# A change to a kernel

A Trainium2 kernel in raw Bass. Each change is traced through the code before it is run; then its result is given, and at the end why.

## The inputs

From the reference program:

~~~python
kernel_name = 'mk_seq_postln_d1_jaxref_r8_eb6085'
_drawn_inputs = setup_inputs
def setup_inputs(seed: int=0):
    np.random.seed(seed)
    _w = jnp.asarray
    def _L0_attn_setup():
        import jax, jax.numpy as jnp
        import numpy as np
        MAX_DIST = 8
        GUIDANCE_WEIGHT = 0.4
        EPS_MAG = 1e-06
        EPS_COS = 1e-08
        EPS_WSUM = 1e-08
        key = jax.random.key(seed)
        k1, k2 = jax.random.split(key)
        embeddings = jax.random.normal(k1, (4, 256, 128), dtype=jnp.float32)
        guidance_trajectories = jax.random.normal(k2, (64, 128), dtype=jnp.float32)
        return {'embeddings': embeddings, 'guidance_trajectories': guidance_trajectories}
    _L0_attn_in = _L0_attn_setup()
    def _L0_ffn_setup():
        import jax, jax.numpy as jnp
        import numpy as np
        B, S, D, F, E = (4, 256, 128, 512, 8)
        LN_EPS = 1e-05
        key = jax.random.key(seed)
        ks = jax.random.split(key, 6)
        sc = 0.02
        return {'x': jax.random.normal(ks[0], (B, S, D), dtype=jnp.float32), 'Wr': jax.random.normal(ks[1], (D, E), dtype=jnp.float32) * sc, 'br': jnp.zeros((E,), jnp.float32), 'ln_g': jnp.ones((D,), jnp.float32), 'ln_b': jnp.zeros((D,), jnp.float32), 'W1': jax.random.normal(ks[2], (E, D, F), dtype=jnp.float32) * sc, 'b1': jnp.zeros((E, F), jnp.float32), 'W2': jax.random.normal(ks[3], (E, F, D), dtype=jnp.float32) * sc, 'b2': jnp.zeros((E, D), jnp.float32)}
    _L0_ffn_in = _L0_ffn_setup()
    _d = {'L0_attn_embeddings': _L0_attn_in['embeddings'], 'L0_attn_guidance_trajectories': _L0_attn_in['guidance_trajectories'], 'L0_ffn_Wr': _L0_ffn_in['Wr'], 'L0_ffn_br': _L0_ffn_in['br'], 'L0_ffn_ln_g': _L0_ffn_in['ln_g'], 'L0_ffn_ln_b': _L0_ffn_in['ln_b'], 'L0_ffn_W1': _L0_ffn_in['W1'], 'L0_ffn_b1': _L0_ffn_in['b1'], 'L0_ffn_W2': _L0_ffn_in['W2'], 'L0_ffn_b2': _L0_ffn_in['b2']}
    _x0 = _d['L0_attn_embeddings']
    _d['L0_attn_embeddings'] = jax.random.normal(jax.random.fold_in(jax.random.key(seed), 1), (16, 256, 128), dtype=_x0.dtype)
    del _x0
    return _d
def setup_inputs(seed=0):
    import zlib
    import numpy as np
    out = dict(_drawn_inputs(seed))
    spreads = {'L0_ffn_br': (0.0, 0.376),
     'L0_ffn_ln_g': (1.0, 0.6),
     'L0_ffn_ln_b': (0.0, 0.8),
     'L0_ffn_b1': (0.0, 0.8),
     'L0_ffn_b2': (0.0, 0.463)}
    factors = {'L0_ffn_Wr': 2.717, 'L0_ffn_W1': 4.831, 'L0_ffn_W2': 3.854}
    for name, (base, spread) in spreads.items():
        noise = np.random.default_rng([zlib.crc32(name.encode()), seed]).standard_normal(out[name].shape)
        drawn = base * np.exp(spread * noise) if base else spread * noise
        out[name] = jnp.asarray(drawn.astype(out[name].dtype))
    for name, factor in factors.items():
        out[name] = (out[name] * factor).astype(out[name].dtype)
    return out
~~~

## The kernel

This version passes the check below. Parts that the changes do not touch are left out, as marked.

~~~python
from contextlib import ExitStack
import numpy as np
import concourse.bass as bass
from concourse import mybir
F32 = mybir.dt.float32
F16 = mybir.dt.float16
BF16 = mybir.dt.bfloat16
I32 = mybir.dt.int32
ALU = mybir.AluOpType
ACT = mybir.ActivationFunctionType
AX = mybir.AxisListType
P = 128
B, S, D = 16, 256, 128
T = B * S
E, FF = 8, 512
FC = FF // P
G = 64
W = 8
NT = 4
NU = T // (NT * P)
REG = T + P
PADROW = E * REG
NB = (T + E * (P - 1)) // P
ROW = D + 4
UN = 8
GR = 2
NB1, U1 = 16, 6
NB2 = NB - NB1
READ_1, TABLE_1, READ_2, TABLE_2 = 1, 8, 9, 18
LN_EPS = 1e-5
EPS_MAG, EPS_COS, EPS_WSUM, GUIDE = 1e-6, 1e-8, 1e-8, 0.4
POW2_MASK = 0x7F800000
ROOT_MAGIC = 0x5F3759DF
C_BAND = 0
C_ID = C_BAND + 4 * P
C_LT = C_ID + P
C_REG = C_LT + P
C_REV = C_REG + E
C_BLK = C_REV + E
C_TOK = C_BLK + NB
C_EID = C_TOK + NU * NT
C_N = C_EID + 1
def constants():
    c = np.zeros((P, C_N), np.float32)
    for s in range(1, S):
        w = min(s, W)
        for j in range(w):
            i = s - w + j
            v = np.float32(0.1) + np.float32(0.9) * np.float32(j) / np.float32(max(w - 1, 1)) if w > 1 else 0.1
            c[i // 2, C_BAND + (2 * (i % 2) + s % 2) * P + s // 2] = v
    c[:, C_ID:C_ID + P] = np.eye(P)
    c[:, C_LT:C_LT + P] = np.triu(np.ones((P, P)), 1)
    c[:, C_REG:C_REG + E] = np.arange(E) * REG
    c[:, C_REV:C_REV + E] = E - np.arange(E)
    c[:, C_BLK:C_BLK + NB] = np.arange(NB)
    p = np.arange(P)
    for u in range(NU):
        for k in range(NT):
            c[:, C_TOK + u * NT + k] = (2 * u + k // 2) * S + 2 * p + k % 2
    c[:, C_EID] = np.where((p % 32 < E) & (p < 96), p % 32, -1)
    return c
def build(nc, x, guide, wr, br, ln_g, ln_b, w1, b1, w2, b2, cst, rows, out):
    with ExitStack() as ctx:
        def sb(name, shape, dt=F32):
            return ctx.enter_context(nc.sbuf_tensor(name, shape, dt))
        def sem(name):
            return ctx.enter_context(nc.semaphore(name))
        bank = [ctx.enter_context(nc.psum_tensor(f"bank{i}", [P, 512], F32)) for i in range(8)]
        C = sb("C", [P, C_N])
        lt16 = sb("lt16", [P, P], BF16)
        ones16 = sb("ones16", [P, P], BF16)
        ones = sb("ones", [P, P])
# ... lines 73 to 99 left out
        X = sb("X", [P, B, 2, D])
        XN = sb("XN", [P, B, D])
        Dd = [sb(f"Dd{i}", [P, 2, 2, D]) for i in range(3)]
        sq = sb("sq", [P, NT, D])
        N = [sb(f"N{i}", [P, NT, D]) for i in range(2)]
        V = [sb(f"V{i}", [P, NT, D + 1]) for i in range(3)]
        nT = sb("nT", [P, NT * P])
        ET = [sb(f"ET{i}", [G, NT * P]) for i in range(2)]
# ... lines 108 to 117 left out
        Y = [sb(f"Y{i}", [P, NT, D]) for i in range(2)]
        bn = sb("bn", [P, NT, 6])
        mv = [sb(f"mv{i}", [P, NT, 2]) for i in range(2)]
        R = [sb(f"R{i}", [P, NT, ROW]) for i in range(NU)]
# ... lines 122 to 129 left out
        place = [sb(f"place{i}", [P, NT], I32) for i in range(NU)]
        full = sb("full", [P, E])
        used_end = sb("used_end", [P, E + 1])
        used = sb("used", [P, E])
        first = sb("first", [P, E + 1])
        cend2 = sb("cend2", [P, E])
        nblk = sb("nblk", [P, E])
        nblk_i = sb("nblk_i", [P, E], I32)
        pl = sb("pl", [P, NT, E])
        cnt = sb("cnt", [P, E])
        cend = sb("cend", [P, E])
        jump = sb("jump", [P, E])
        past = sb("past", [P, NB, E])
        past2 = sb("past2", [P, NB, E])
        blk = sb("blk", [P, 3, NB])
        blk_e = sb("blk_e", [P, 4 * (-(-NB // 4))], I32)
        blk_row = sb("blk_row", [P, 4 * (-(-NB // 4))], I32)
        pad_row = sb("pad_row", [P, E], I32)
        sel16 = sb("sel16", [96, NB], BF16)
        padt = sb("padt", [P, ROW])
        XRs = sb("XR", [P, UN, ROW])
        XR = [XRs[:, i, :] for i in range(UN)]
# ... lines 152 to 165 left out
        OUT = [sb(f"OUT{i}", [P, D]) for i in range(UN)]
        ld = {n: sem("ld_" + n) for n in ("cst", "guide", "small", "x0", "x1", "x2", "x3", "w1", "w2", "bias", "gb")}
        names = ("zeroed diff sumsq rmag vars rstd tokens mags tanh scales wsum zi ss q counts esum slots kept carried "
                 "sum_place y_half bns aggrs lgs lmax mag firsts rmax equal both most scaling rooting n np nT_ps nT_sb sims_ps ET "
                 "infl_ps V traj_ps y x1c x1 xT_ps xT_sb logits_ps shifted exped onehot rank_ps placed "
                 "counted guide_sq guide_norm guided guideT_ps guideT split_hi split_lo sums sums_ps sums_read gains roots_in roots scales_w "
                 "bias_hi bias_rest tot_ps tabled split_w1 pads_ready").split()
        s = {n: sem(n) for n in names}
        scattered = [sem(f"scattered{i}") for i in range(4)]
        padded = sem("padded")
        every = {n: sem("every_" + n) for n in "token xs xh xl hl z xT_ps xt h_ps hh y_ps z0 bn mv sd rec shift out".split()}
        row_loaded = [sem(f"row_loaded{i}") for i in range(UN)]
        stored = [sem(f"stored{i}") for i in range(UN)]
# ... lines 179 to 181 left out
        infl_ps, traj_ps, xT_ps, log_ps = [bank[2], bank[3]], [bank[4], bank[5]], bank[6], bank[7]
        sums_ps = bank[2][:, 320:336]
        rank_ps = bank[7][:, 340:340 + NT * E]
        def tile_of(banks, k):
            return banks[k // 2][:, (k % 2) * (D + 1):(k % 2 + 1) * (D + 1)]
        def pair(b):
            return b[:, 0:2 * (D + 1)].rearrange("p (k d) -> p k d", k=2)
        block = ctx.enter_context(nc.Block())
        MAG, INV, CN, MT, Q, ZI, WI, SS, RV, VP, WR = range(11)
        def after(eng, signal, count):
            if not isinstance(count, int) or count > 0:
                eng.wait_ge(signal, count)
        def steps(stages):
            hi = max(lead for lead, _ in stages)
            lo = min(lead for lead, _ in stages)
            for b in range(-hi, NB - lo):
                for lead, f in stages:
                    if 0 <= b + lead < NB:
                        f(lambda d, turn=(b + lead) // UN: turn + d, (b + lead) % UN)
        def blocks(turn, k):
            return turn * UN + k + 1
        def members(count, k):
            n = count(0) * UN + k
            return n % GR + 1 if n % GR == GR - 1 or n == NB - 1 else 0
        def group(count, k):
            return (count(0) * UN + k) // GR + 1
        def pads(eng, first, n):
            at = [eng.alloc_register(f"pad_row{first + e}") for e in range(n)]
            eng.load(at, pad_row[0:1, first:first + n])
            for e in range(n):
                r = eng.snap(at[e], min_val=0, max_val=PADROW - P)
                eng.dma_start(rows[bass.ds(r, P), :], padt[:, :]).then_inc(padded, 16)
        @block.sync
        def _(sp):
# ... lines 216 to 219 left out
            def next_rows(b0, b1, which):
                if b1 < B:
                    sp.dma_start(XN[:, b0:b1, :], nv[b0 * P:b1 * P, :].rearrange("(b p) d -> p b d", p=P)).then_inc(ld[which], 16)
                else:
                    sp.dma_start(XN[:, b0:B - 1, :], nv[b0 * P:(B - 1) * P, :].rearrange("(b p) d -> p b d", p=P)).then_inc(ld[which], 16)
                    sp.dma_start(XN[0:P - 1, B - 1, :], nv[(B - 1) * P:B * P - 1, :]).then_inc(ld[which], 16)
                    sp.dma_start(XN[P - 1:P, B - 1, :], nxt[T - 1:T, :]).then_inc(ld[which], 16)
# ... lines 227 to 233 left out
            sp.dma_start(Wr[:, :], wr).then_inc(ld["small"], 16)
            sp.dma_start(brb[:, :], br.rearrange("(a e) -> a e", a=1).to_broadcast([P, E])).then_inc(ld["small"], 16)
            sp.dma_start(gb[:, 0:1], ln_g.rearrange("(d a) -> d a", a=1)).then_inc(ld["gb"], 16)
            sp.dma_start(gb[:, 1:2], ln_b.rearrange("(d a) -> d a", a=1)).then_inc(ld["gb"], 16)
# ... lines 238 to 241 left out
            sp.dma_start(W2[:, :, :, :], w2.rearrange("e (c p) d -> p e c d", p=P)).then_inc(ld["w2"], 16)
            sp.wait_ge(s["pads_ready"], 1)
            sp.dma_start(rows[PADROW:PADROW + P, :], padt[:, :]).then_inc(padded, 16)
            sp.wait_ge(s["tabled"], TABLE_1)
            for i in range(U1 // 2):
                sp.wait_ge(scattered[i], 16 * NT * 2)
            held_row = [sp.alloc_register(f"row{i}") for i in range(2 * UN)]
            row = {}
            def load_rows(first):
                n, half = min(UN, NB - first), first // UN % 2 * UN
                sp.load(held_row[half:half + n], blk_row[0:1, first:first + n])
                for j in range(n):
                    row[first + j] = sp.snap(held_row[half + j], min_val=0, max_val=PADROW)
            def load(count, k):
                after(sp, every["z0"], blocks(count(-1), k))
                after(sp, every["token"], group(lambda d: count(d - 1), k))
                sp.dma_start(XR[k], rows[bass.ds(row[count(0) * UN + k], P), :]).then_inc(row_loaded[k], 16)
            load_rows(0)
            load_rows(UN)
            for b in range(NB):
                if b == UN:
                    sp.wait_ge(s["tabled"], READ_2)
                    pads(sp, 0, E // 2)
                    pads(sp, E // 2, E // 2)
                if b == NB1:
                    sp.wait_ge(s["tabled"], TABLE_2)
                    sp.wait_ge(padded, 16 * (E + 1))
                    sp.wait_ge(scattered[3], 16 * NT * 2)
                    load_rows(NB1)
                if b > NB1 and b % UN == UN // 2 and b + UN // 2 < NB:
                    load_rows(b + UN // 2)
                load(lambda d, turn=b // UN: turn + d, b % UN)
            for k in range(UN):
                sp.wait_ge(stored[k], 16 * (NB // UN + (k < NB % UN)))
        @block.gpsimd
        def _(pool):
            pool.memset(bias[:, :], 0.0)
            pool.memset(carry[:, :], 0.0)
            pool.memset(carry16[:, :], 0.0)
            pool.memset(padt[:, :], 0.0)
            pool.memset(sums[:, :], 0.0)
            pool.memset(used_end[:, 0:1], 0.0)
            pool.memset(first[:, E:E + 1], float(PADROW))
            pool.memset(epsc[:, :], LN_EPS)
            pool.memset(tiny[:, :], 1e-36)
            pool.memset(half[:, :], -0.5)
            for i in range(NU):
                pool.memset(R[i][:, :, D + 3:D + 4], 0.0)
            pool.memset(ones[:, :], 1.0)
            pool.memset(ones16[:, :], 1.0)
            pool.memset(gdz[:, D:D + 1], 1.0).then_inc(s["zeroed"], 1)
            pool.wait_ge(s["zeroed"], 1)
            pool.memset(padt[:, D + 2:D + 3].bitcast(I32), T).then_inc(s["pads_ready"], 1)
            def mag_roots(u):
                pool.wait_ge(s["sumsq"], u + 1)
                if u >= 2:
                    pool.wait_ge(s["mags"], u - 1)
                pool.tensor_tensor(rmag[u % 2][:, :], guarded[:, :], half[:, :], ALU.pow).then_inc(s["rmag"], 1)
            def std_roots(u):
                pool.wait_ge(s["vars"], u + 1)
                pool.tensor_tensor(rstd[u % 2][:, :, :], vars_[u % 2][:, :, :], half[:, :].unsqueeze(1).to_broadcast([P, 2, NT]), ALU.pow).then_inc(s["rstd"], 1)
            def tokens():
                for u in range(NU):
                    a = pool.tensor_copy(R[u][:, :, D + 2].bitcast(I32), C[:, C_TOK + u * NT:C_TOK + (u + 1) * NT])
                a.then_inc(s["tokens"], 1)
            def weight_roots():
                pool.wait_ge(s["roots_in"], 1)
                pool.tensor_tensor(roots[:, 0:4], norms[:, 0:4], half[:, :], ALU.pow).then_inc(s["roots"], 1)
            def scatter(u):
                pool.wait_ge(s["placed"], u + 1)
                pool.wait_ge(s["x1"], u + 1)
                pool.wait_ge(s["both"], 2 * u + 2)
                if u == 0:
                    pool.wait_ge(s["tokens"], 1)
                for k in range(NT):
                    pool.indirect_dma_start(
                        out=rows[:, :], out_offset=bass.IndirectOffsetOnAxis(ap=place[u][:, k:k + 1], axis=0),
                        in_=R[u][:, k, :], in_offset=None).then_inc(scattered[u // 2], 16)
            pool.wait_ge(s["guide_sq"], 1)
            pool.tensor_scalar(gst[:, 1:2], gst[:, 0:1], EPS_COS ** 2, None, ALU.max).then_inc(s["guide_sq"], 1)
            pool.wait_ge(s["guide_sq"], 2)
            pool.tensor_tensor(gst[:, 2:3], gst[:, 1:2], half[0:G, 0:1], ALU.pow).then_inc(s["guide_norm"], 1)
            pool.wait_ge(ld["cst"], 16)
            for i in range(-1, NU + 4):
# ... lines 326 to 333 left out
                if i >= 4:
                    scatter(i - 4)
            def token(count, k):
                n = members(count, k)
                if n:
                    for j in range(k - n + 1, k + 1):
                        pool.wait_ge(row_loaded[j], count(1) * 16)
                        after(pool, stored[j], (count(0) - 1) * 16)
                    pool.tensor_scalar(cgs[:, k - n + 1:k + 1], XRs[:, k - n + 1:k + 1, D], scl[:, 3:4], None, ALU.mult)
                    at = count(0) % 2 * UN + k
                    pool.tensor_copy(toks[:, at - n + 1:at + 1], XRs[:, k - n + 1:k + 1, D + 2].bitcast(I32)).then_inc(every["token"], 1)
            def store(count, k):
                at = count(0) % 2 * UN + k
                pool.wait_ge(every["token"], group(count, k))
                pool.wait_ge(every["out"], blocks(count(0), k))
                pool.indirect_dma_start(
                    out=out[:, :], out_offset=bass.IndirectOffsetOnAxis(ap=toks[:, at:at + 1], axis=0),
                    in_=OUT[k][:, :], in_offset=None, bounds_check=T - 1, oob_is_err=False).then_inc(stored[k], 16)
            steps([(3, token), (-4, store)])
        @block.tensor
        def _(pe):
            def spin(ps, n):
                for _ in range(n):
                    pe.matmul(ps, ones16[:, :], ones16[:, :].unsqueeze(1).to_broadcast([P, 4, P]), start=True, stop=True)
            pe.wait_ge(s["guided"], 1)
            pe.wait_ge(ld["cst"], 16)
            pe.transpose(log_ps[:, 128:128 + G], gdn[:, :], ident[0:G, 0:G]).then_inc(s["guideT_ps"], 1)
            def infl(u):
                pe.wait_ge(s["ET"], u + 1)
                if u >= 1:
                    pe.wait_ge(s["V"], u)
                if u == 4:
                    pe.wait_ge(s["sums"], 5)
                    pe.wait_ge(s["gains"], 1)
                    pe.matmul(sums_ps, ones[:, :], sums[:, :], start=True, stop=True).then_inc(s["sums_ps"], 1)
                for k in range(NT):
                    m = pe.matmul(tile_of(infl_ps, k), ET[u % 2][:, k * P:(k + 1) * P], gdz[:, :], start=True, stop=True)
                m.then_inc(s["infl_ps"], 1)
            def xT_(u):
                pe.wait_ge(s["x1"], u + 1)
                if u >= 1:
                    pe.wait_ge(s["xT_sb"], u)
                for k in range(NT):
                    m = pe.transpose(xT_ps[:, k * P:(k + 1) * P], R[u][:, k, 0:D], ident)
                m.then_inc(s["xT_ps"], 1)
            def nT_(u):
                if u >= 1:
                    pe.wait_ge(s["nT_sb"], u)
                    spin(nT_ps[:, :], 1)
                pe.wait_ge(s["n"], u + 1)
                for k in range(NT):
                    m = pe.transpose(nT_ps[:, k * P:(k + 1) * P], N[u % 2][:, k, :], ident)
                m.then_inc(s["nT_ps"], 1)
# ... lines 387 to 415 left out
            def sims(u):
                pe.wait_ge(s["nT_sb"], u + 1)
                if u == 0:
                    pe.wait_ge(s["guideT"], 1)
                if u >= 1:
                    pe.wait_ge(s["ET"], u)
                pe.matmul(sims_ps[0:G, :], gdT[:, :], nT[:, :], start=True, stop=True).then_inc(s["sims_ps"], 1)
            def rank(u):
                pe.wait_ge(s["onehot"], u + 1)
                if u >= 1:
                    pe.wait_ge(s["counted"], u)
                pe.matmul(rank_ps, lt16[:, :], oh16[:, :, :], start=True, stop=False)
                pe.matmul(rank_ps, ones16[:, :], carry16[:, :].unsqueeze(1).to_broadcast([P, NT, E]), start=False, stop=False)
                for k in range(1, NT):
                    m = pe.matmul(rank_ps[:, k * E:], ones16[:, :], oh16[:, 0:NT - k, :], start=False, stop=k == NT - 1)
                m.then_inc(s["rank_ps"], 1)
# ... lines 432 to 453 left out
            pe.wait_ge(s["counted"], NU)
            pe.matmul(log_ps[:, 300:300 + E], ones16[:, :], carry16[:, :], start=True, stop=True).then_inc(s["tot_ps"], 1)
            pe.wait_ge(s["tabled"], READ_2)
            def b_xT(count, k):
                pe.wait_ge(every["xs"], blocks(count(0), k))
                pe.transpose(bank[7 * (k % 2)][:, 0:P], xs[k][:, :], ident).then_inc(every["xT_ps"], 1)
            held_expert = [pe.alloc_register(f"expert{i}") for i in range(2 * UN)]
            expert = {}
            def load_experts(first):
                n, half = min(UN, NB - first), first // UN % 2 * UN
                pe.load(held_expert[half:half + n], blk_e[0:1, first:first + n])
                for j in range(n):
                    expert[first + j] = pe.snap(held_expert[half + j], min_val=0, max_val=E - 1)
            def b_next(count, k):
                if k == UN // 2 and (count(0) + 1) * UN < NB:
                    if (count(0) + 1) * UN == NB1:
                        pe.wait_ge(s["tabled"], TABLE_2)
                    load_experts((count(0) + 1) * UN)
            def b_h(count, k):
                if count(0) * UN + k == 0:
                    load_experts(0)
                e = expert[count(0) * UN + k]
                sel = sel16[:, count(0) * UN + k:count(0) * UN + k + 1].to_broadcast([96, P])
                pe.wait_ge(every["xl"], blocks(count(0), k))
                if count(0) * UN + k == 0:
                    spin(bank[4][:, :], 3)
                    pe.wait_ge(s["split_w1"], 1)
                for c in range(FC):
                    h = bank[1 + k % 4][:, c * P:(c + 1) * P]
                    pe.matmul(h, bias3[:, c * P:(c + 1) * P], sel, start=True, stop=False)
                    wh, wl = (w[:, bass.ds(e, 1), c * P:(c + 1) * P] for w in (W1h, W1l))
                    pe.matmul(h, wh, xh[k][:, :], start=False, stop=False)
                    pe.matmul(h, wh, xl[k][:, :], start=False, stop=False)
                    m = pe.matmul(h, wl, xh[k][:, :], start=False, stop=True)
                m.then_inc(every["h_ps"], 1)
# ... lines 489 to 507 left out
            def sumsq(u):
                act.wait_ge(s["diff"], u + 1)
                for k in range(NT):
                    act.activation(sq[:, k, :], Dd[u % 3][:, k // 2, k % 2, :], ACT.Square, accum_out=sumsq_in[u % 2][:, k:k + 1])
                act.drain()
                if u >= 1:
                    act.wait_ge(s["rmag"], u)
                act.activation(guarded[:, :], sumsq_in[u % 2][:, :], ACT.Identity, bias=tiny[:, 0:1]).then_inc(s["sumsq"], 1)
            def tanh(u):
                act.wait_ge(s["mags"], u + 1)
                act.activation(st[u % 3][:, MT, :], st[u % 3][:, MAG, :], ACT.Tanh, scale=2.0).then_inc(s["tanh"], 1)
            def np_(u):
                act.wait_ge(s["scales"], u + 1)
                if u >= 3:
                    act.wait_ge(s["traj_ps"], u - 2)
                for k in range(NT):
                    act.activation(V[u % 3][:, k, 0:D], Dd[u % 3][:, k // 2, k % 2, :], ACT.Identity, scale=st[u % 3][:, CN, k:k + 1])
                act.activation(V[u % 3][:, :, D], st[u % 3][:, MT, :], ACT.Identity).then_inc(s["np"], 1)
            def nT_(u):
                act.wait_ge(s["nT_ps"], u + 1)
                if u >= 1:
                    act.wait_ge(s["sims_ps"], u)
                act.activation(nT[:, :], nT_ps[:, :], ACT.Identity).then_inc(s["nT_sb"], 1)
            def et(u):
                act.wait_ge(s["sims_ps"], u + 1)
                if u >= 2:
                    act.wait_ge(s["infl_ps"], u - 1)
                act.activation(ET[u % 2][:, :], sims_ps[0:G, :], ACT.Exp, scale=2.0).then_inc(s["ET"], 1)
            def x1(u):
                act.wait_ge(s["x1c"], u + 1)
                for k in range(NT):
                    a = act.activation(R[u][:, k, 0:D], Y[u % 2][:, k, :], ACT.Identity,
                                       scale=rstd[u % 2][:, 0, k:k + 1], bias=st[u % 3][:, WR, k:k + 1])
                a.then_inc(s["x1"], 1)
            def xT_(u):
                act.wait_ge(s["xT_ps"], u + 1)
                if u >= 1:
                    act.wait_ge(s["logits_ps"], u)
                act.activation(xT[:, :], xT_ps[:, :], ACT.Identity).then_inc(s["xT_sb"], 1)
            def rexp(u):
                act.wait_ge(s["shifted"], u + 1)
                act.activation(ex[:, :, :], lg[:, :, :], ACT.Exp).then_inc(s["exped"], 1)
            def squares(w, q):
                if q == 0:
                    act.wait_ge(ld["w1" if w is W1 else "w2"], 16)
                act.activation(junk[:, :], w[:, 2 * q:2 * q + 2], ACT.Square, accum_out=sums[:, (8 if w is W1 else 4) + q:(9 if w is W1 else 5) + q])
                act.drain()
                if q % 2:
                    act.nop().then_inc(s["sums"], 1)
            def squares_bias():
                act.wait_ge(ld["bias"], 96)
                act.wait_ge(ld["gb"], 32)
                act.activation(junk[0:96, 0:FF], bias[:, 0:FF], ACT.Square, accum_out=sums[0:96, 12:13])
                act.drain()
                act.nop().then_inc(s["sums"], 1)
                act.activation(sums[:, 13:15], gb[:, :], ACT.Square).then_inc(s["sums"], 1)
            def weights_hi(q):
                act.wait_ge(s["scaling"], 6)
                e = 2 * q
                act.activation(W1h[:, e:e + 2, :], W1[:, e:e + 2, :], ACT.Identity, scale=scl[:, 1:2])
                act.activation(W2hl[:, e:e + 2, :, 0:D], W2[:, e:e + 2, :, :], ACT.Identity,
                               scale=scl[:, 2:3]).then_inc(s["split_hi"], 1)
# ... lines 570 to 612 left out
            def b_xs(count, k):
                act.wait_ge(row_loaded[k], count(1) * 16)
                act.activation(xs[k][:, :], XR[k][:, 0:D], ACT.Identity, scale=XR[k][:, D + 1:D + 2]).then_inc(every["xs"], 1)
            def b_xt(count, k):
                act.wait_ge(every["xT_ps"], blocks(count(0), k))
                act.activation(xt[k][:, :], bank[7 * (k % 2)][:, 0:P], ACT.Identity, scale=gbs[:, 0:1], bias=gbs[:, 1:2]).then_inc(every["xt"], 1)
            def b_xh(count, k):
                act.wait_ge(every["xt"], blocks(count(0), k))
                act.activation(xh[k][:, :], xt[k][:, :], ACT.Identity).then_inc(every["xh"], 1)
            def b_hh(count, k):
                act.wait_ge(every["h_ps"], blocks(count(0), k))
                act.activation(hh[k][:, :], bank[1 + k % 4][:, :], ACT.Relu).then_inc(every["hh"], 1)
            def b_sd(count, k):
                n = members(count, k)
                if n:
                    act.wait_ge(every["mv"], blocks(count(0), k))
                    act.activation(sd[k // GR][:, 0, 0:n], mv2[k // GR][:, 0:n, 1], ACT.Sqrt, bias=epsc[:, 0:1]).then_inc(every["sd"], 1)
            def b_fin(count, k):
                after(act, stored[k], count(0) * 16)
                act.wait_ge(every["shift"], group(count, k))
                scale, shift = (sd[k // GR][:, row, k % GR:k % GR + 1] for row in (1, 2))
                act.activation(OUT[k][:, :], z[k][:, :], ACT.Identity, scale=scale, bias=shift).then_inc(every["out"], 1)
            steps([(5, b_xs), (1, b_hh), (4, b_xt), (-4, b_fin), (-2, b_sd), (4, b_xh)])
        @block.vector
        def _(dve):
# ... lines 638 to 644 left out
            def guide():
                dve.wait_ge(s["guide_norm"], 1)
                ts(gdn[:, :], gd[:, :], gst[:, 2:3], None, ALU.mult).then_inc(s["guided"], 1)
                dve.wait_ge(ld["cst"], 16)
                dve.tensor_copy(lt16[:, :], C[:, C_LT:C_LT + P])
                dve.wait_ge(s["guideT_ps"], 1)
                dve.tensor_copy(gdT[:, :], log_ps[:, 128:128 + G]).then_inc(s["guideT"], 1)
            def diff(u, part):
                b = slice(2 * u, 2 * u + 2)
                if part == 0:
                    g = [0, 1, 1, 2, 2, 3, 3, 3][u]
                    dve.wait_ge(ld[f"x{g}"], 32 if g < 3 else 64)
                    if u >= 3:
                        dve.wait_ge(s["np"], u - 2)
                    tt(Dd[u % 3][:, :, 0, :], X[:, b, 1, :], X[:, b, 0, :], ALU.subtract)
                else:
                    tt(Dd[u % 3][:, :, 1, :], XN[:, b, :], X[:, b, 1, :], ALU.subtract).then_inc(s["diff"], 1)
# ... lines 662 to 668 left out
                def influence(k):
                    a = stt(V[v % 3][:, k, 0:D], tile_of(infl_ps, k)[:, 0:D], sv[:, Q, k:k + 1], V[v % 3][:, k, 0:D], ALU.mult, ALU.add)
                    if k == NT - 1:
                        a.then_inc(s["V"], 1)
                def weight_sums():
                    dve.wait_ge(s["infl_ps"], v + 1)
                    for h in range(2):
                        a = dve.reciprocal(sv[:, ZI, 2 * h:2 * h + 2].unsqueeze(2), pair(infl_ps[h])[:, :, D:D + 1])
                    a.then_inc(s["zi"], 1)
                def quotients():
                    dve.wait_ge(s["zi"], v + 1)
                    tt(sv[:, Q, :], sv[:, ZI, :], sv[:, MT, :], ALU.mult).then_inc(s["q"], 1)
                def influences():
                    quotients()
                    dve.wait_ge(s["q"], v + 1)
                    dve.wait_ge(s["np"], v + 1)
                    for k in range(NT):
                        influence(k)
# ... lines 687 to 701 left out
                def trajectory(k):
                    a = stt(Y[y % 2][:, k, :], tile_of(traj_ps, k)[:, 0:D], sy[:, SS, k:k + 1], X[:, 2 * y + k // 2, k % 2, :], ALU.mult, ALU.add)
                    if k % 2:
                        a.then_inc(s["y_half" if k == 1 else "y"], 1)
                def direction(k):
                    a = ts(N[f % 2][:, k, :], Dd[f % 3][:, k // 2, k % 2, :], sf[:, INV, k:k + 1], None, ALU.mult)
                    if k == NT - 1:
                        a.then_inc(s["n"], 1)
# ... lines 710 to 901 left out
            def maxima(q):
                if q == 2:
                    dve.wait_ge(ld["w2"], 16)
                dve.tensor_reduce(most[:, q - 2:q - 1], W2[:, 2 * q:2 * q + 2, :, :], AX.XYZ, ALU.max, apply_absolute_value=True).then_inc(s["most"], 1)
            def gain_sums():
                dve.wait_ge(s["most"], 2)
                tt(sums[:, 6:8], most[:, :], most[:, :], ALU.mult)
                dve.wait_ge(s["sums"], 4)
                ts(sums[:, 0:4], sums[:, 8:12], sums[:, 13:14], None, ALU.mult).then_inc(s["gains"], 1)
# ... lines 911 to 956 left out
            def split_bias(piece):
                if piece == 0:
                    dve.wait_ge(s["bias_hi"], 1)
                    tt(bias_r[:, :], bias[:, :], bias3[:, :], ALU.subtract).then_inc(s["bias_rest"], 1)
                else:
                    dve.wait_ge(s["bias_hi"], 2)
                    tt(bias3[64:96, :], bias_r[64:96, :], bias_m[64:96, :], ALU.subtract)
            def first_table(step):
                n = NB1
                if step == 0:
                    dve.wait_ge(s["tot_ps"], 1)
                    dve.tensor_copy(nblk_i[:, :], log_ps[:, 300:300 + E]).then_inc(s["tabled"], 1)
                elif step == 1:
                    dve.wait_ge(s["tabled"], 1)
                    ts(nblk_i[:, :], nblk_i[:, :], 7, None, ALU.arith_shift_right).then_inc(s["tabled"], 1)
                elif step == 2:
                    dve.wait_ge(s["tabled"], 2)
                    dve.tensor_copy(full[:, :], nblk_i[:, :]).then_inc(s["tabled"], 1)
                elif step == 3:
                    dve.wait_ge(s["tabled"], 3)
                    dve.tensor_tensor_scan(cend[:, :], ones[:, 0:E], full[:, :], 0.0, ALU.mult, ALU.add)
                    ts(jump[:, :], full[:, :], -float(P), float(REG), ALU.mult, ALU.add).then_inc(s["tabled"], 1)
                elif step == 4:
                    dve.wait_ge(s["tabled"], 4)
                    tt(past[:, 0:n, :], cend[:, :].unsqueeze(1).to_broadcast([P, n, E]),
                       C[:, C_BLK:C_BLK + n].unsqueeze(2).to_broadcast([P, n, E]), ALU.is_le).then_inc(s["tabled"], 1)
                elif step == 5:
                    dve.wait_ge(s["tabled"], 5)
                    dve.tensor_reduce(blk[:, 0, 0:n], past[:, 0:n, :], AX.X, ALU.add)
                    tt(past2[:, 0:n, :], past[:, 0:n, :], jump[:, :].unsqueeze(1).to_broadcast([P, n, E]), ALU.mult).then_inc(s["tabled"], 1)
                elif step == 6:
                    dve.wait_ge(s["tabled"], 6)
                    dve.tensor_reduce(blk[:, 1, 0:n], past2[:, 0:n, :], AX.X, ALU.add)
                    dve.tensor_copy(blk_e[:, 0:n], blk[:, 0, 0:n])
                    ts(sel16[:, 0:n], blk[0:96, 0, 0:n], C[0:96, C_EID:C_EID + 1], None, ALU.is_equal).then_inc(s["tabled"], 1)
                elif step == 7:
                    dve.wait_ge(s["tabled"], 7)
                    stt(blk_row[:, 0:n], C[:, C_BLK:C_BLK + n], float(P), blk[:, 1, 0:n], ALU.mult, ALU.add).then_inc(s["tabled"], 1)
            def second_table(step):
                n, m = NB2, slice(NB1, NB)
                if step == 0:
                    dve.wait_ge(s["tot_ps"], 2)
                    ts(nblk_i[:, :], log_ps[:, 300:300 + E], float(P - 1), None, ALU.add)
                    tt(pad_row[:, :], log_ps[:, 300:300 + E], C[:, C_REG:C_REG + E], ALU.add).then_inc(s["tabled"], 1)
                elif step == 1:
                    dve.wait_ge(s["tabled"], 9)
                    ts(nblk_i[:, :], nblk_i[:, :], 7, None, ALU.arith_shift_right)
                    ts(used_end[:, 1:E + 1], cend[:, :], float(NB1), None, ALU.min).then_inc(s["tabled"], 1)
                elif step == 2:
                    dve.wait_ge(s["tabled"], 10)
                    dve.tensor_copy(nblk[:, :], nblk_i[:, :])
                    tt(used[:, :], used_end[:, 1:E + 1], used_end[:, 0:E], ALU.subtract).then_inc(s["tabled"], 1)
                elif step == 3:
                    dve.wait_ge(s["tabled"], 11)
                    tt(nblk[:, :], nblk[:, :], used[:, :], ALU.subtract)
                    stt(first[:, 0:E], used[:, :], float(P), C[:, C_REG:C_REG + E], ALU.mult, ALU.add).then_inc(s["tabled"], 1)
                elif step == 4:
                    dve.wait_ge(s["tabled"], 12)
                    dve.tensor_tensor_scan(cend2[:, :], ones[:, 0:E], nblk[:, :], 0.0, ALU.mult, ALU.add)
                    tt(jump[:, :], first[:, 1:E + 1], first[:, 0:E], ALU.subtract).then_inc(s["tabled"], 1)
                elif step == 5:
                    dve.wait_ge(s["tabled"], 13)
                    stt(jump[:, :], nblk[:, :], -float(P), jump[:, :], ALU.mult, ALU.add)
                    tt(past[:, m, :], cend2[:, :].unsqueeze(1).to_broadcast([P, n, E]),
                       C[:, C_BLK:C_BLK + n].unsqueeze(2).to_broadcast([P, n, E]), ALU.is_le).then_inc(s["tabled"], 1)
                elif step == 6:
                    dve.wait_ge(s["tabled"], 14)
                    dve.tensor_reduce(blk[:, 0, m], past[:, m, :], AX.X, ALU.add)
                    tt(past2[:, m, :], past[:, m, :], jump[:, :].unsqueeze(1).to_broadcast([P, n, E]), ALU.mult).then_inc(s["tabled"], 1)
                elif step == 7:
                    dve.wait_ge(s["tabled"], 15)
                    dve.tensor_reduce(blk[:, 1, m], past2[:, m, :], AX.X, ALU.add)
                    ts(blk[:, 0, m], blk[:, 0, m], float(E - 1), None, ALU.min).then_inc(s["tabled"], 1)
                elif step == 8:
                    dve.wait_ge(s["tabled"], 16)
                    stt(blk[:, 2, m], C[:, C_BLK:C_BLK + n], float(P), blk[:, 1, m], ALU.mult, ALU.add)
                    dve.tensor_copy(blk_e[:, m], blk[:, 0, m])
                    ts(sel16[:, m], blk[0:96, 0, m], C[0:96, C_EID:C_EID + 1], None, ALU.is_equal).then_inc(s["tabled"], 1)
                elif step == 9:
                    dve.wait_ge(s["tabled"], 17)
                    ts(blk_row[:, m], blk[:, 2, m], first[:, 0:1], float(PADROW), ALU.add, ALU.min).then_inc(s["tabled"], 1)
            def split_lo1(q):
                dve.wait_ge(s["split_hi"], q + 1)
                e2 = slice(2 * q, 2 * q + 2)
                stt(W1l[:, e2, :], W1[:, e2, :], scl[:, 1:2], W1h[:, e2, :], ALU.mult, ALU.subtract)
            def split_lo2(q):
                e2 = slice(2 * q, 2 * q + 2)
                w = W2hl[:, e2, :, :].rearrange("p e c d -> p (e c) d")
                stt(w[:, :, D:2 * D], W2[:, e2, :, :].rearrange("p e c d -> p (e c) d"), scl[:, 2:3], w[:, :, 0:D], ALU.mult, ALU.subtract)
# ... lines 1046 to 1051 left out
                    split_lo1(0)
                    first_table(6)
                    first_table(7)
                    split_lo2(0)
                if i == 10:
                    split_lo1(1)
            second_table(0)
            split_lo1(2)
            split_lo1(3)
            dve.drain().then_inc(s["split_w1"], 1)
            def b_split(count, k):
                n = count(0) * UN + k
                if n < 3:
                    split_lo2(n + 1)
                if n == 2:
                    dve.drain().then_inc(s["split_lo"], 1)
            def b_table(count, k):
                n = count(0) * UN + k
                for step in (2 * n + 1, 2 * n + 2):
                    if step < 10:
                        second_table(step)
            def b_xl(count, k):
                dve.wait_ge(every["xh"], blocks(count(0), k))
                tt(xl[k][:, :], xt[k][:, :], xh[k][:, :], ALU.subtract).then_inc(every["xl"], 1)
            def b_hl(count, k):
                j = (k - 2) % UN
                after(dve, every["z"], blocks(count((k - 2) // UN), j))
                dve.wait_ge(every["hh"], blocks(count(0), k))
                stt(hl[k][:, :], bank[1 + k % 4][:, :], 0.0, hh[k][:, :], ALU.max, ALU.subtract).then_inc(every["hl"], 1)
            def b_z0(count, k):
                dve.wait_ge(every["token"], group(count, k))
                dve.wait_ge(every["y_ps"], blocks(count(0), k))
                stt(z0[k][:, :], bank[5 + k % 2][:, 0:D], cg[k], XR[k][:, 0:D], ALU.mult, ALU.add).then_inc(every["z0"], 1)
            def b_z(count, k):
                dve.wait_ge(every["z0"], blocks(count(0), k))
                stt(z[k][:, :], bank[5 + k % 2][:, D:2 * D], cg[k], z0[k][:, :], ALU.mult, ALU.add).then_inc(every["z"], 1)
            def b_bn(count, k):
                dve.wait_ge(every["z"], blocks(count(0), k))
                dve.bn_stats(bn2[k][:, :], z[k][:, :]).then_inc(every["bn"], 1)
            def b_mv(count, k):
                dve.wait_ge(every["bn"], blocks(count(0), k))
                dve.bn_aggr(mv2[k // GR][:, k % GR, :], bn2[k][:, :]).then_inc(every["mv"], 1)
            def b_rec(count, k):
                n = members(count, k)
                if n:
                    dve.wait_ge(every["sd"], group(count, k))
                    dve.reciprocal(sd[k // GR][:, 1, 0:n], sd[k // GR][:, 0, 0:n]).then_inc(every["rec"], 1)
            def b_shift(count, k):
                n = members(count, k)
                if n:
                    dve.wait_ge(every["rec"], group(count, k))
                    stt(sd[k // GR][:, 2, 0:n], mv2[k // GR][:, 0:n, 0], -1.0, sd[k // GR][:, 1, 0:n], ALU.mult, ALU.mult).then_inc(every["shift"], 1)
            steps([(1, b_hl), (0, b_z0), (-1, b_mv), (-2, b_rec), (0, b_z), (4, b_xl), (-2, b_shift), (0, b_bn), (0, b_table), (4, b_split)])
def kernel(**inputs):
    import concourse.bacc as bacc
    from concourse.bass_utils import run_bass_kernel_spmd
    nc = bacc.Bacc("TRN2", target_bir_lowering=False, num_devices=1)
    arrays, aps = {}, []
    names = ("attn_embeddings", "attn_guidance_trajectories", "ffn_Wr", "ffn_br", "ffn_ln_g", "ffn_ln_b",
             "ffn_W1", "ffn_b1", "ffn_W2", "ffn_b2")
    for name in names:
        a = np.ascontiguousarray(inputs["L0_" + name])
        arrays["in_" + name] = a
        aps.append(nc.dram_tensor("in_" + name, a.shape, mybir.dt.from_np(a.dtype), kind="ExternalInput").ap())
    arrays["in_constants"] = constants()
    aps.append(nc.dram_tensor("in_constants", (P, C_N), F32, kind="ExternalInput").ap())
    rows = nc.dram_tensor("rows", (PADROW + P, ROW), F32, kind="Internal").ap()
    out = nc.dram_tensor("out", (T, D), F32, kind="ExternalOutput").ap()
    build(nc, *aps, rows, out)
    r = run_bass_kernel_spmd(nc, [arrays], core_ids=[0])
    return r.results[0]["out"].reshape(B, S, D)
~~~

## The check

Each version is built for the chip and then run in the instruction-level simulator with its race detector on. The run must end, and the outputs must be finite and agree with the reference within bounds. A version can fail by a data race, a semaphore race, a deadlock, NaN or inf, wrong values, a read of memory that it has not written, or a refusal by the build. The simulator fills memory that was never written with NaN and refuses most reads of bytes that still belong to an earlier tile.

## Change 1, to the kernel above

~~~diff
--- before.py
+++ after.py
@@ -26,7 +26,7 @@
 GR = 2
 NB1, U1 = 16, 6
 NB2 = NB - NB1
-READ_1, TABLE_1, READ_2, TABLE_2 = 1, 8, 9, 18
+READ_1, TABLE_1, READ_2, SHIFTED_2, TABLE_2 = 1, 8, 9, 10, 13
 LN_EPS = 1e-5
 EPS_MAG, EPS_COS, EPS_WSUM, GUIDE = 1e-6, 1e-8, 1e-8, 0.4
 POW2_MASK = 0x7F800000
@@ -39,7 +39,8 @@
 C_BLK = C_REV + E
 C_TOK = C_BLK + NB
 C_EID = C_TOK + NU * NT
-C_N = C_EID + 1
+C_ROW = C_EID + 1
+C_N = C_ROW + NB
 def constants():
     c = np.zeros((P, C_N), np.float32)
     for s in range(1, S):
@@ -58,6 +59,7 @@
         for k in range(NT):
             c[:, C_TOK + u * NT + k] = (2 * u + k // 2) * S + 2 * p + k % 2
     c[:, C_EID] = np.where((p % 32 < E) & (p < 96), p % 32, -1)
+    c[:, C_ROW:C_ROW + NB] = np.arange(NB) * P
     return c
 def build(nc, x, guide, wr, br, ln_g, ln_b, w1, b1, w2, b2, cst, rows, out):
     with ExitStack() as ctx:
@@ -133,7 +135,12 @@
         used = sb("used", [P, E])
         first = sb("first", [P, E + 1])
         cend2 = sb("cend2", [P, E])
-        nblk = sb("nblk", [P, E])
+        rest = [sb(f"rest{i}", [P, 4 + E]) for i in range(3)]
+        less = sb("less", [P, E])
+        fours = [sb(f"fours{i}", [P, NB2, 4]) for i in range(2)]
+        twos = [sb(f"twos{i}", [P, NB2, 2]) for i in range(2)]
+        expert_2 = sb("expert_2", [P, NB2])
+        over_2 = sb("over_2", [P, NB2])
         nblk_i = sb("nblk_i", [P, E], I32)
         pl = sb("pl", [P, NT, E])
         cnt = sb("cnt", [P, E])
@@ -169,7 +176,7 @@
                  "sum_place y_half bns aggrs lgs lmax mag firsts rmax equal both most scaling rooting n np nT_ps nT_sb sims_ps ET "
                  "infl_ps V traj_ps y x1c x1 xT_ps xT_sb logits_ps shifted exped onehot rank_ps placed "
                  "counted guide_sq guide_norm guided guideT_ps guideT split_hi split_lo sums sums_ps sums_read gains roots_in roots scales_w "
-                 "bias_hi bias_rest tot_ps tabled split_w1 pads_ready").split()
+                 "bias_hi bias_rest tot_ps tabled table_2 split_w1 pads_ready").split()
         s = {n: sem(n) for n in names}
         scattered = [sem(f"scattered{i}") for i in range(4)]
         padded = sem("padded")
@@ -264,7 +271,7 @@
                     pads(sp, 0, E // 2)
                     pads(sp, E // 2, E // 2)
                 if b == NB1:
-                    sp.wait_ge(s["tabled"], TABLE_2)
+                    sp.wait_ge(s["table_2"], TABLE_2)
                     sp.wait_ge(padded, 16 * (E + 1))
                     sp.wait_ge(scattered[3], 16 * NT * 2)
                     load_rows(NB1)
@@ -282,6 +289,8 @@
             pool.memset(sums[:, :], 0.0)
             pool.memset(used_end[:, 0:1], 0.0)
             pool.memset(first[:, E:E + 1], float(PADROW))
+            for i in range(3):
+                pool.memset(rest[i][:, 0:4], 0.0)
             pool.memset(epsc[:, :], LN_EPS)
             pool.memset(tiny[:, :], 1e-36)
             pool.memset(half[:, :], -0.5)
@@ -349,7 +358,53 @@
                 pool.indirect_dma_start(
                     out=out[:, :], out_offset=bass.IndirectOffsetOnAxis(ap=toks[:, at:at + 1], axis=0),
                     in_=OUT[k][:, :], in_offset=None, bounds_check=T - 1, oob_is_err=False).then_inc(stored[k], 16)
-            steps([(3, token), (-4, store)])
+            def second_table():
+                m, t = slice(NB1, NB), s["table_2"]
+                tt, ts = pool.tensor_tensor, pool.tensor_scalar
+                more = [r[:, 4:4 + E] for r in rest]
+                by_block = C[:, C_BLK:C_BLK + NB2].unsqueeze(2).to_broadcast([P, NB2, E])
+                pool.wait_ge(s["tabled"], SHIFTED_2)
+                ts(used_end[:, 1:E + 1], cend[:, :], float(NB1), None, ALU.min).then_inc(t, 1)
+                pool.wait_ge(t, 1)
+                pool.tensor_copy(more[0], nblk_i[:, :])
+                tt(used[:, :], used_end[:, 1:E + 1], used_end[:, 0:E], ALU.subtract).then_inc(t, 1)
+                pool.wait_ge(t, 2)
+                tt(more[0], more[0], used[:, :], ALU.subtract)
+                ts(first[:, 0:E], used[:, :], float(P), None, ALU.mult).then_inc(t, 1)
+                pool.wait_ge(t, 3)
+                tt(first[:, 0:E], first[:, 0:E], C[:, C_REG:C_REG + E], ALU.add)
+                ts(less[:, :], more[0], -float(P), None, ALU.mult)
+                tt(more[1], more[0], rest[0][:, 3:3 + E], ALU.add).then_inc(t, 1)
+                pool.wait_ge(t, 4)
+                tt(more[2], more[1], rest[1][:, 2:2 + E], ALU.add)
+                tt(jump[:, :], first[:, 1:E + 1], first[:, 0:E], ALU.subtract).then_inc(t, 1)
+                pool.wait_ge(t, 5)
+                tt(cend2[:, :], more[2], rest[2][:, 0:E], ALU.add)
+                tt(jump[:, :], jump[:, :], less[:, :], ALU.add).then_inc(t, 1)
+                pool.wait_ge(t, 6)
+                tt(past[:, m, :], cend2[:, :].unsqueeze(1).to_broadcast([P, NB2, E]), by_block, ALU.is_le).then_inc(t, 1)
+                pool.wait_ge(t, 7)
+                tt(past2[:, m, :], past[:, m, :], jump[:, :].unsqueeze(1).to_broadcast([P, NB2, E]), ALU.mult)
+                tt(fours[0][:, :, :], past[:, m, 0:4], past[:, m, 4:8], ALU.add).then_inc(t, 1)
+                pool.wait_ge(t, 8)
+                tt(twos[0][:, :, :], fours[0][:, :, 0:2], fours[0][:, :, 2:4], ALU.add)
+                tt(fours[1][:, :, :], past2[:, m, 0:4], past2[:, m, 4:8], ALU.add).then_inc(t, 1)
+                pool.wait_ge(t, 9)
+                tt(blk[:, 0, m], twos[0][:, :, 0], twos[0][:, :, 1], ALU.add)
+                tt(twos[1][:, :, :], fours[1][:, :, 0:2], fours[1][:, :, 2:4], ALU.add).then_inc(t, 1)
+                pool.wait_ge(t, 10)
+                ts(expert_2[:, :], blk[:, 0, m], float(E - 1), None, ALU.min)
+                tt(over_2[:, :], twos[1][:, :, 0], twos[1][:, :, 1], ALU.add).then_inc(t, 1)
+                pool.wait_ge(t, 11)
+                pool.tensor_copy(blk_e[:, m], expert_2[:, :])
+                ts(sel16[:, m], expert_2[0:96, :], C[0:96, C_EID:C_EID + 1], None, ALU.is_equal)
+                tt(blk[:, 1, m], over_2[:, :], C[:, C_ROW:C_ROW + NB2], ALU.add).then_inc(t, 1)
+                pool.wait_ge(t, 12)
+                ts(blk_row[:, m], blk[:, 1, m], first[:, 0:1], float(PADROW), ALU.add, ALU.min).then_inc(t, 1)
+            def table(count, k):
+                if count(0) == 0 and k == UN - 1:
+                    second_table()
+            steps([(3, token), (3, table), (-4, store)])
         @block.tensor
         def _(pe):
             def spin(ps, n):
@@ -467,7 +522,7 @@
             def b_next(count, k):
                 if k == UN // 2 and (count(0) + 1) * UN < NB:
                     if (count(0) + 1) * UN == NB1:
-                        pe.wait_ge(s["tabled"], TABLE_2)
+                        pe.wait_ge(s["table_2"], TABLE_2)
                     load_experts((count(0) + 1) * UN)
             def b_h(count, k):
                 if count(0) * UN + k == 0:
@@ -992,49 +1047,10 @@
                 elif step == 7:
                     dve.wait_ge(s["tabled"], 7)
                     stt(blk_row[:, 0:n], C[:, C_BLK:C_BLK + n], float(P), blk[:, 1, 0:n], ALU.mult, ALU.add).then_inc(s["tabled"], 1)
-            def second_table(step):
-                n, m = NB2, slice(NB1, NB)
-                if step == 0:
-                    dve.wait_ge(s["tot_ps"], 2)
-                    ts(nblk_i[:, :], log_ps[:, 300:300 + E], float(P - 1), None, ALU.add)
-                    tt(pad_row[:, :], log_ps[:, 300:300 + E], C[:, C_REG:C_REG + E], ALU.add).then_inc(s["tabled"], 1)
-                elif step == 1:
-                    dve.wait_ge(s["tabled"], 9)
-                    ts(nblk_i[:, :], nblk_i[:, :], 7, None, ALU.arith_shift_right)
-                    ts(used_end[:, 1:E + 1], cend[:, :], float(NB1), None, ALU.min).then_inc(s["tabled"], 1)
-                elif step == 2:
-                    dve.wait_ge(s["tabled"], 10)
-                    dve.tensor_copy(nblk[:, :], nblk_i[:, :])
-                    tt(used[:, :], used_end[:, 1:E + 1], used_end[:, 0:E], ALU.subtract).then_inc(s["tabled"], 1)
-                elif step == 3:
-                    dve.wait_ge(s["tabled"], 11)
-                    tt(nblk[:, :], nblk[:, :], used[:, :], ALU.subtract)
-                    stt(first[:, 0:E], used[:, :], float(P), C[:, C_REG:C_REG + E], ALU.mult, ALU.add).then_inc(s["tabled"], 1)
-                elif step == 4:
-                    dve.wait_ge(s["tabled"], 12)
-                    dve.tensor_tensor_scan(cend2[:, :], ones[:, 0:E], nblk[:, :], 0.0, ALU.mult, ALU.add)
-                    tt(jump[:, :], first[:, 1:E + 1], first[:, 0:E], ALU.subtract).then_inc(s["tabled"], 1)
-                elif step == 5:
-                    dve.wait_ge(s["tabled"], 13)
-                    stt(jump[:, :], nblk[:, :], -float(P), jump[:, :], ALU.mult, ALU.add)
-                    tt(past[:, m, :], cend2[:, :].unsqueeze(1).to_broadcast([P, n, E]),
-                       C[:, C_BLK:C_BLK + n].unsqueeze(2).to_broadcast([P, n, E]), ALU.is_le).then_inc(s["tabled"], 1)
-                elif step == 6:
-                    dve.wait_ge(s["tabled"], 14)
-                    dve.tensor_reduce(blk[:, 0, m], past[:, m, :], AX.X, ALU.add)
-                    tt(past2[:, m, :], past[:, m, :], jump[:, :].unsqueeze(1).to_broadcast([P, n, E]), ALU.mult).then_inc(s["tabled"], 1)
-                elif step == 7:
-                    dve.wait_ge(s["tabled"], 15)
-                    dve.tensor_reduce(blk[:, 1, m], past2[:, m, :], AX.X, ALU.add)
-                    ts(blk[:, 0, m], blk[:, 0, m], float(E - 1), None, ALU.min).then_inc(s["tabled"], 1)
-                elif step == 8:
-                    dve.wait_ge(s["tabled"], 16)
-                    stt(blk[:, 2, m], C[:, C_BLK:C_BLK + n], float(P), blk[:, 1, m], ALU.mult, ALU.add)
-                    dve.tensor_copy(blk_e[:, m], blk[:, 0, m])
-                    ts(sel16[:, m], blk[0:96, 0, m], C[0:96, C_EID:C_EID + 1], None, ALU.is_equal).then_inc(s["tabled"], 1)
-                elif step == 9:
-                    dve.wait_ge(s["tabled"], 17)
-                    ts(blk_row[:, m], blk[:, 2, m], first[:, 0:1], float(PADROW), ALU.add, ALU.min).then_inc(s["tabled"], 1)
+            def read_totals():
+                dve.wait_ge(s["tot_ps"], 2)
+                ts(nblk_i[:, :], log_ps[:, 300:300 + E], float(P - 1), None, ALU.add)
+                tt(pad_row[:, :], log_ps[:, 300:300 + E], C[:, C_REG:C_REG + E], ALU.add).then_inc(s["tabled"], 1)
             def split_lo1(q):
                 dve.wait_ge(s["split_hi"], q + 1)
                 e2 = slice(2 * q, 2 * q + 2)
@@ -1055,8 +1071,10 @@
                     split_lo2(0)
                 if i == 10:
                     split_lo1(1)
-            second_table(0)
+            read_totals()
             split_lo1(2)
+            dve.wait_ge(s["tabled"], READ_2)
+            ts(nblk_i[:, :], nblk_i[:, :], 7, None, ALU.arith_shift_right).then_inc(s["tabled"], 1)
             split_lo1(3)
             dve.drain().then_inc(s["split_w1"], 1)
             def b_split(count, k):
@@ -1065,11 +1083,6 @@
                     split_lo2(n + 1)
                 if n == 2:
                     dve.drain().then_inc(s["split_lo"], 1)
-            def b_table(count, k):
-                n = count(0) * UN + k
-                for step in (2 * n + 1, 2 * n + 2):
-                    if step < 10:
-                        second_table(step)
             def b_xl(count, k):
                 dve.wait_ge(every["xh"], blocks(count(0), k))
                 tt(xl[k][:, :], xt[k][:, :], xh[k][:, :], ALU.subtract).then_inc(every["xl"], 1)
@@ -1101,7 +1114,7 @@
                 if n:
                     dve.wait_ge(every["rec"], group(count, k))
                     stt(sd[k // GR][:, 2, 0:n], mv2[k // GR][:, 0:n, 0], -1.0, sd[k // GR][:, 1, 0:n], ALU.mult, ALU.mult).then_inc(every["shift"], 1)
-            steps([(1, b_hl), (0, b_z0), (-1, b_mv), (-2, b_rec), (0, b_z), (4, b_xl), (-2, b_shift), (0, b_bn), (0, b_table), (4, b_split)])
+            steps([(1, b_hl), (0, b_z0), (-1, b_mv), (-2, b_rec), (0, b_z), (4, b_xl), (-2, b_shift), (0, b_bn), (4, b_split)])
 def kernel(**inputs):
     import concourse.bacc as bacc
     from concourse.bass_utils import run_bass_kernel_spmd
~~~

### Trace

1. The hunks in order.
   - Constants: `SHIFTED_2 = 10`, and `TABLE_2` goes from 18 to 13. `C_ROW` follows `C_EID`, and `C` grows by NB columns holding block*128.
   - Buffers: `nblk` goes. `rest` x3 [P,12], `less`, `fours` x2, `twos` x2, `expert_2` and `over_2` arrive. A semaphore `table_2` is added.
   - sync: the `b == NB1` wait moves to `table_2`. gpsimd: memset of `rest[i][:, 0:4]`, a new `second_table`, and `steps` gains `(3, table)`.
   - tensor: the `b_next` wait moves to `table_2`. vector: `second_table` becomes `read_totals` plus one shift, and `b_table` goes.

2. Sizes. NB = (4096 + 8*127)//128 = 39, so NB2 = 23 and `m` is 16..38. `past[:, m, :]` is [P,23,8], `fours` [P,23,4], `twos` [P,23,2], and `blk[:, 0, m]` [P,23]. `C[:, C_ROW:C_ROW + NB2]` holds 0,128,...,2816, the old `C_BLK * P`. Every operand pair agrees in shape. Growth is roughly 1.6 KiB per partition; many buffer declarations are left out, so a total cannot be formed.

3. Does `table_2` reach 13, and does each wait match? The `.then_inc(t, 1)` lines follow `used_end` (1), `used` (2), `first` mult (3), `more[1]` (4), `jump` subtract (5), `jump` add (6), `past` (7), `fours[0]` (8), `fours[1]` (9), `twos[1]` (10), `over_2` (11), `blk[:, 1, m]` (12) and `blk_row` (13). The waits between run 1 to 12. Only gpsimd increments it, and nothing clears it. Thirteen equals `TABLE_2`.

4. Does `tabled` still serve its readers? `first_table` steps 0 to 7 give 8, `read_totals` gives 9, and the shift gives 10. The sync wait and the PE wait on `READ_2` = 9 need `pad_row` and the end of the PSUM reads. Both reads of `log_ps[:, 300:300 + E]` precede or carry increment 9. The shift touches only `nblk_i` in SBUF, so PE's later transposes into bank 7 meet no new reader. The shift's own read after write is covered by `dve.wait_ge(s["tabled"], READ_2)`.

5. Pool-to-Pool dependencies. The Trainium skill's GPSIMD page warns that consecutive Pool instructions are no barrier between the Q7 cores, though each core takes its share in order; all operands here stay on their own partitions. Does any group nevertheless hold a read of a value written in the same group?
   - After 2: `more[0]` is rewritten from `more[0]` and `used`; `first` reads `used`. Independent.
   - After 3: `first` gains C_REG; `less` and `more[1]` read `more[0]`, which group 3 finished. Independent.
   - After 4: `more[2]` reads `more[1]` and `rest[1]`; `jump` reads `first`. Both came from group 4.
   - After 5: `cend2` reads `more[2]`; `jump` adds `less`. Earlier groups.
   - After 7: `past2` and `fours[0]` read `past`. After 8: `twos[0]` reads `fours[0]`, and `fours[1]` reads `past2`, both from group 8.
   - After 9 to 12: `blk[:, 0, m]` from `twos[0]`, `expert_2` from `blk`, `blk_e` and `sel16` from `expert_2`, `blk_row` from `blk[:, 1, m]`.
   Each consumer is at least one waited group later. A group's increment sits on its last instruction, and the in-order cores have finished the earlier members by then.

6. Does the shifted-add scan equal the removed `tensor_tensor_scan`? `more` is `rest[:, 4:12]`. `rest[0][:, 3:11]` is `more[0]` shifted by one, with column 3 zero. `rest[1][:, 2:10]` shifts by two, and `rest[2][:, 0:8]` by four. With counts a0..a7, `more[1]` at 7 is a7+a6, `more[2]` at 7 is a7+a6+a5+a4, and `cend2` at 7 adds `more[2]` at 3, which is a3+a2+a1+a0. The full prefix sum results. At index 0 only padding zeros are added.

7. Who writes the padding before it is read? The memsets of `rest[i][:, 0:4]` stand before the `gdz` memset that increments `zeroed`, and gpsimd waits for `zeroed` before going on. Columns 4 to 11 are written by groups 2, 4 and 5 before their reads. `first[:, E:E + 1]` and `used_end[:, 0:1]` come from the same memset series. `C` is covered by `pool.wait_ge(ld["cst"], 16)`; the line that loads it is left out.

8. Arithmetic of the row. Formerly `jump` was first difference minus 128*nblk; now `less = -128*more[0]` is added after `more[0]` lost `used`. Same value. The row was blk*128 + sum(past*jump) + first[0], capped at PADROW = 33792; now `over_2 + C_ROW`, then `first[:, 0:1]` and the cap. All integers are far below 2^24, so fp32 is exact. The expert is `min(sum, 7)` before the copy, as formerly.

9. Crossing engines on shared buffers. `jump`, `past`, `past2`, `cend` and `blk` were used by VectorE in `first_table`. Could Pool overwrite `jump` under the read of step 5? Pool waits `tabled >= 10`, and that read completes by 6. `nblk_i` is read by Pool after increment 10, and no printed VectorE line writes it later. `sel16`, `blk_e` and `blk_row` columns 16 up are disjoint from the columns 0 to 15 that PE and sync may be reading.

10. Could the new position hang? On gpsimd, `table` acts for block 7, at b = 4, after `token` of block 7. That token needs rows 6 and 7, which sync loads in the first turn without waiting for `z0` or tokens. `second_table` then needs only `tabled` 10, reached before VectorE's block loop: `split_lo1(2)` waits for `split_hi` 3 from ScalarE, and `read_totals` for `tot_ps` 2 from PE. Neither printed wait depends on a store or on token 8. Store 0 follows in the same trip.

11. The consumers. PE reaches `b_next` with count 1 short of block 16 at block 12, and sync at b = 16. Both need `table_2` 13, which Pool gives without block 8 or later. After that, tokens for 8 onward proceed. The removed `b_table` took with it only waits on `tabled` 9 to 17, whose consumers moved too. Leads on VectorE keep the maximum 4 and minimum -2, so the other stages hold their places.

12. Legality on GpSimd. All new operands are SBUF; `log_ps` stays with VectorE. Used are `tensor_copy`, `tensor_tensor` with add, subtract, mult, is_le, and `tensor_scalar` with mult, min, add, is_equal and the pointer scalars `first[:, 0:1]` and `C[0:96, C_EID:C_EID + 1]`. Gpsimd already runs `tensor_scalar` with the pointer `scl[:, 3:4]`. The 96-partition `sel16` write starts at partition 0. The Trainium skill gives no ban on these comparisons.

13. Weighing. No fault follows from the printed lines. The riskiest new access is Pool's in-place reuse of `jump` and its chain through `rest`, closed by `pool.wait_ge(s["tabled"], SHIFTED_2)` and the numbered waits on `t`. Residual doubt lies in SBUF room and builder acceptance of the GpSimd forms. The forecast is a pass.

Verdict before the run: it passes the check (chance of passing: 88 in 100).

### Result

The version was refused by the build.

~~~text
AssertionError: tensor_tensor on nc.gpsimd: is_le with in0 dt.float32, in1 dt.float32 and out dt.float32 has no Pool-engine datapath: with a floating-point out the Pool engine runs only pow, or add, subtract and mult on floating-point inputs (neuron-cc: NCC_IBIR766 "the Pool engine only supports pow/add/subtract/mult for float TensorTensor", or NCC_IXCG966 / NCC_IXCG083 when in0 is a 32- or 64-bit integer); use nc.vector.tensor_tensor
  line 407, in _: steps([(3, token), (3, table), (-4, store)])
  line 207, in steps: f(lambda d, turn=(b + lead) // UN: turn + d, (b + lead) % UN)
  line 406, in table: second_table()
  line 385, in second_table: tt(past[:, m, :], cend2[:, :].unsqueeze(1).to_broadcast([P, NB2, E]), by_block, ALU.is_le).then_inc(t, 1)
~~~

## Trying a fix

The build refuses `tensor_tensor` on gpsimd with `is_le`, float32 inputs and a float32 output: for a floating output the Pool engine has only pow, or add, subtract and mult. The traceback names the line that writes `past[:, m, :]` from `cend2` and `by_block`. Change 1 brought this VectorE comparison to Pool through the alias `tt = pool.tensor_tensor`. No other `tt` in `second_table` uses an operation outside that list. A repair has to supply the same 0 or 1 per block and expert on Pool. Since `cend2 <= block` equals `cend2 - block <= 0`, a subtract followed by a `tensor_scalar` comparison does it. The second instruction reads the first's output, so it needs its own tick; later waits and `TABLE_2` rise by one. Moving the comparison back to VectorE would undo part of the purpose.

~~~diff
--- before.py
+++ after.py
@@ -27,5 +27,5 @@
 NB1, U1 = 16, 6
 NB2 = NB - NB1
-READ_1, TABLE_1, READ_2, SHIFTED_2, TABLE_2 = 1, 8, 9, 10, 13
+READ_1, TABLE_1, READ_2, SHIFTED_2, TABLE_2 = 1, 8, 9, 10, 14
 LN_EPS = 1e-5
 EPS_MAG, EPS_COS, EPS_WSUM, GUIDE = 1e-6, 1e-8, 1e-8, 0.4
@@ -383,22 +383,24 @@
                 tt(jump[:, :], jump[:, :], less[:, :], ALU.add).then_inc(t, 1)
                 pool.wait_ge(t, 6)
-                tt(past[:, m, :], cend2[:, :].unsqueeze(1).to_broadcast([P, NB2, E]), by_block, ALU.is_le).then_inc(t, 1)
+                tt(past[:, m, :], cend2[:, :].unsqueeze(1).to_broadcast([P, NB2, E]), by_block, ALU.subtract).then_inc(t, 1)
                 pool.wait_ge(t, 7)
+                ts(past[:, m, :], past[:, m, :], 0.0, None, ALU.is_le).then_inc(t, 1)
+                pool.wait_ge(t, 8)
                 tt(past2[:, m, :], past[:, m, :], jump[:, :].unsqueeze(1).to_broadcast([P, NB2, E]), ALU.mult)
                 tt(fours[0][:, :, :], past[:, m, 0:4], past[:, m, 4:8], ALU.add).then_inc(t, 1)
-                pool.wait_ge(t, 8)
+                pool.wait_ge(t, 9)
                 tt(twos[0][:, :, :], fours[0][:, :, 0:2], fours[0][:, :, 2:4], ALU.add)
                 tt(fours[1][:, :, :], past2[:, m, 0:4], past2[:, m, 4:8], ALU.add).then_inc(t, 1)
-                pool.wait_ge(t, 9)
+                pool.wait_ge(t, 10)
                 tt(blk[:, 0, m], twos[0][:, :, 0], twos[0][:, :, 1], ALU.add)
                 tt(twos[1][:, :, :], fours[1][:, :, 0:2], fours[1][:, :, 2:4], ALU.add).then_inc(t, 1)
-                pool.wait_ge(t, 10)
+                pool.wait_ge(t, 11)
                 ts(expert_2[:, :], blk[:, 0, m], float(E - 1), None, ALU.min)
                 tt(over_2[:, :], twos[1][:, :, 0], twos[1][:, :, 1], ALU.add).then_inc(t, 1)
-                pool.wait_ge(t, 11)
+                pool.wait_ge(t, 12)
                 pool.tensor_copy(blk_e[:, m], expert_2[:, :])
                 ts(sel16[:, m], expert_2[0:96, :], C[0:96, C_EID:C_EID + 1], None, ALU.is_equal)
                 tt(blk[:, 1, m], over_2[:, :], C[:, C_ROW:C_ROW + NB2], ALU.add).then_inc(t, 1)
-                pool.wait_ge(t, 12)
+                pool.wait_ge(t, 13)
                 ts(blk_row[:, m], blk[:, 1, m], first[:, 0:1], float(PADROW), ALU.add, ALU.min).then_inc(t, 1)
             def table(count, k):
~~~

Subtract is on the message's list, and the differences are small integers, exact in fp32, so the flags keep their values. Fourteen increments now match the waits 1 to 13 and `TABLE_2` = 14 in both consumers. The new risk is `is_le` in a Pool `tensor_scalar`; the `is_equal` for `sel16` and the integer output `blk_row`, further down, were never reached by the build either. The message limits only `tensor_tensor`, so a pass is likelier than not. Chance of passing: 80 in 100.

The patched version passed the check.

The run confirms that the build takes the float32 subtract, the `tensor_scalar` with `is_le`, the `is_equal` for `sel16` and the integer `blk_row`, and that the values agree; the patched version was not run on a chip. The patch cures the fault for the check. The second tick orders a real read after write. It gives up only the one-instruction comparison, and the whole table stays on Pool. `first_table` keeps its `is_le` on VectorE, where nothing needs mending.

## Why change 1 failed

The rule comes from the builder's message: on Pool a `tensor_tensor` with a floating-point output is limited to pow, or to add, subtract and mult on floating-point inputs. Before the change the engine protected this comparison: it stood in step 5 of VectorE's `second_table`. `first_table` step 4 still makes the same kind of comparison there. The version was refused at build, so none of its waits or values was tested.

On a chip. The build refuses this version, so no program exists and nothing reaches a chip.

The trace in hindsight. Step 12 went wrong. It listed `is_le` among the `tensor_tensor` operations and rested its legality on the absence of a ban. It treated an operation that VectorE accepts as legal on GpSimd in the same instruction form. The printed Pool code before the change showed `tensor_tensor` only with `ALU.pow`; `is_le` between two tensors stood only on VectorE, so the moved line had no printed precedent on its new engine. The step's other comparison, `is_equal` in a `tensor_scalar`, was accepted in the patched version.

The counts in steps 2 and 3 hold for the failing version: NB 39, NB2 23, 13 increments. Step 13 named builder acceptance as residual doubt without naming the line, and its forecast of a pass was wrong.

To carry over. When arithmetic moves from VectorE to GpSimd, check each operation together with its instruction form and dtypes: for a `tensor_tensor` on Pool with a floating-point output the builder takes only pow, or add, subtract and mult on floating-point inputs, so it refuses any other operation there, a comparison such as `is_le` included. A subtract followed by a `tensor_scalar` comparison with 0.0 was accepted here.
